# A change to a kernel

A Trainium2 kernel in Tile for eight cores. Each change is traced through the code before it is run; then its result is given, and at the end why.

## The inputs

From the reference program:

~~~python
kernel_name = 'mk_adaln_d1_jaxref_r4_68db62'
~~~

The reference program's inputs, by name, type and shape, before any split over the cores:

~~~text
L0_attn_x: bfloat16 [8, 512, 256]
L0_attn_wq: bfloat16 [256, 256]
L0_attn_wk: bfloat16 [256, 256]
L0_attn_wv: bfloat16 [256, 256]
L0_attn_wgq: bfloat16 [256, 128]
L0_attn_wgk: bfloat16 [256, 128]
L0_attn_wgv: bfloat16 [256, 128]
L0_attn_r_out_w: bfloat16 [128, 256]
L0_attn_gate_local_w: bfloat16 [16, 16]
L0_attn_gate_remote_w: bfloat16 [16, 16]
L0_attn_w_out: bfloat16 [256, 256]
L0_ffn_gate_w: bfloat16 [16, 256]
L0_ffn_w1: bfloat16 [16, 256, 1024]
L0_ffn_w2: bfloat16 [16, 1024, 256]
L0_c: bfloat16 [8, 256]
L0_wmod: bfloat16 [256, 1536]
~~~

## The kernel

This version passes the check below.

~~~python
import numpy as np
import ml_dtypes
from concourse import mybir, bass
from concourse.libnrt import TRN2_NUM_CORES_PER_NODE, PhysicalAddress, get_dma_mask_from_physical, logical_to_physical_core_id
NODE = TRN2_NUM_CORES_PER_NODE
G = [list(range(8))]
BF = mybir.dt.bfloat16
F32 = mybir.dt.float32
I16 = mybir.dt.int16
ALU = mybir.AluOpType
ACTF = mybir.ActivationFunctionType
AX = mybir.AxisListType
CAP = 64
LIMIT = 320.0
NEG = -1.0e9
def input_shard_spec():
    m = ("core_a", "core_b", "hbm")
    return {"L0_attn_x": (m, None, None), "L0_c": (m, None)}
def _consts():
    p = np.arange(128)
    ident = np.eye(128)
    ones = np.ones((128, 128))
    tri = (p[:, None] <= p[None, :]).astype(np.float64)
    j, i = np.arange(128)[:, None], np.arange(64)[None, :]
    base = (j > i) & (j <= i + 64)
    mask1 = np.where(base, 0.0, NEG)
    mask0 = np.where(base & (j >= 64), 0.0, NEG)
    lat, s = (p % 64)[:, None], np.arange(512)[None, :]
    lmask = np.where(lat <= s // 8, 0.0, NEG)
    bm8 = (p[:, None] // 16 == np.arange(8)[None, :]).astype(np.float64)
    gmc = (p[:, None, None] // 16 == (2 * np.arange(4)[None, None, :] + np.arange(2)[None, :, None])).astype(np.float64).reshape(128, 8)
    pool = (p[:, None] // 8 == np.arange(16)[None, :]) * 0.125
    e1024 = np.broadcast_to((1024.0 * np.arange(16))[None, None, :], (128, 4, 16)).reshape(128, 64)
    cb = np.concatenate([ident, mask0, mask1, pool, bm8, gmc, tri, ones, e1024, lmask], axis=1)
    par = (((p[:, None] // 16) % 2) == np.arange(2)[None, :]).astype(np.float64)
    half = ((p[:, None] // 64) == np.arange(2)[None, :]).astype(np.float64)
    e64 = np.broadcast_to((1024.0 * np.arange(16) + 1.0)[None, None, :], (128, 4, 16)).reshape(128, 64)
    sc = 1024.0 * (2 * np.arange(8)[None, :] + p[:, None] // 64) + p[:, None] % 64 + 1.0
    cf = np.concatenate([par, half, e64, sc], axis=1)
    return cb.astype(ml_dtypes.bfloat16), cf.astype(np.float32)
def _iota():
    e2, d, s = np.meshgrid(np.arange(2), np.arange(8), np.arange(64), indexing="ij")
    return (1024 * (2 * d + e2) + s + 1).reshape(1, 1024).astype(np.int16)
def kernel(tc, ins, outs):
    nc = tc.nc
    out = outs[0]
    V, S, P, T = nc.vector, nc.scalar, nc.gpsimd, nc.tensor
    x_d, c_d, wmod_d = ins["L0_attn_x"], ins["L0_c"], ins["L0_wmod"]
    cb_np, cf_np = _consts()
    cb_d = nc.inline_tensor(cb_np, name="cbtab")
    cf_d = nc.inline_tensor(cf_np, name="cftab")
    io_d = nc.inline_tensor(_iota(), name="iotab")
    rk_d = nc.inline_tensor(np.tril(np.ones((8, 8)), -1).astype(np.float32), name="rktab")
    idf_d = nc.inline_tensor(np.concatenate([np.eye(128), np.ones((128, 128))], axis=1).astype(np.float32), name="idftab")
    with (
        tc.sbuf_pool(name="sb", bufs=1) as sb,
        tc.sbuf_pool(name="wk", bufs=3) as wk,
        tc.psum_pool(name="ps", bufs=1) as ps,
        nc.allow_non_contiguous_dma(reason="small column loads"),
    ):
        def psS():
            return ps.tile([128, 512], F32, name="psS", tag="s", bufs=4)
        def psM():
            return ps.tile([128, 512], F32, name="psM", tag="m", bufs=2)
        def psO():
            return ps.tile([128, 512], F32, name="psO", tag="o", bufs=1)
        def psX(shape=(128, 512), dt=F32):
            return ps.tile(list(shape), dt, name="psX", tag="x", bufs=1)
        nhalf = sb.tile([128, 2], F32, name="nhalf")
        V.memset(nhalf[:], -0.5)
        dum = sb.tile([128, 1], F32, name="dum")
        V.memset(dum[:], 0.0)
        wz = sb.tile([128, 512], BF, name="wz")
        V.memset(wz[:], 0.0)
        S.activation(dum[:], dum[:], ACTF.Tanh)
        def warm(n, lhsT, rhs):
            pw = psX()
            for _ in range(n):
                last = T.matmul(pw[:], lhsT=lhsT, rhs=rhs, start=True, stop=True)
            return last
        warm(9, wz[:, 0:128], wz[:])
        x_sb = sb.tile([128, 4, 256], BF, name="x_sb")
        x_v = x_d[0].rearrange("(i p) d -> p i d", p=128)
        nc.sync.dma_start(out=x_sb[:, 0:2], in_=x_v[:, 0:2])
        nc.sync.dma_start(out=x_sb[:, 2:4], in_=x_v[:, 2:4])
        c_col = sb.tile([128, 2], BF, name="c_col")
        nc.scalar.dma_start(out=c_col[:], in_=c_d[0].rearrange("(k p) -> p k", p=128))
        cbt = sb.tile([128, cb_np.shape[1]], BF, name="cbt")
        nc.scalar.dma_start(out=cbt[:, 0:288], in_=cb_d[:, 0:288])
        wmod = sb.tile([128, 2, 1536], BF, name="wmod")
        wmod_v = wmod_d.rearrange("(k p) c -> p k c", p=128)
        nc.sync.dma_start(out=wmod[:, :, 0:512], in_=wmod_v[:, :, 0:512])
        def loadw(name, src, n, eng=nc.sync):
            t = sb.tile([128, 2, n], BF, name=name)
            eng.dma_start(out=t[:], in_=src.rearrange("(k p) c -> p k c", p=128))
            return t
        wq = loadw("wq", ins["L0_attn_wq"], 256)
        wkk = loadw("wkk", ins["L0_attn_wk"], 256)
        cft = sb.tile([128, cf_np.shape[1]], F32, name="cft")
        nc.scalar.dma_start(out=cft[:], in_=cf_d[:, :])
        wv = loadw("wv", ins["L0_attn_wv"], 256)
        wgk = loadw("wgk", ins["L0_attn_wgk"], 128)
        wgq = loadw("wgq", ins["L0_attn_wgq"], 128)
        wgv = loadw("wgv", ins["L0_attn_wgv"], 128)
        gcol = sb.tile([128, 2, 2], BF, name="gcol")
        for gi, gn in enumerate(("L0_attn_gate_local_w", "L0_attn_gate_remote_w")):
            P.dma_start(out=gcol[:, gi, :], in_=ins[gn].rearrange("(a j) d -> (j d) a", a=2))
        P.dma_start(out=cbt[:, 288:], in_=cb_d[:, 288:])
        nc.sync.dma_start(out=wmod[:, :, 512:1536], in_=wmod_v[:, :, 512:1536])
        gw_sb = sb.tile([16, 256], BF, name="gw_sb")
        nc.sync.dma_start(out=gw_sb[:], in_=ins["L0_ffn_gate_w"][:, :])
        wo = sb.tile([128, 2, 256], BF, name="wo")
        for e in range(2):
            nc.sync.dma_start(out=wo[:, e, :], in_=ins["L0_attn_w_out"].rearrange("(g e d) c -> e g d c", e=2, d=16)[e])
        rout = sb.tile([128, 256], BF, name="rout")
        nc.sync.dma_start(out=rout[:], in_=ins["L0_attn_r_out_w"][:, :])
        pid = nc.sync.partition_id()
        iota = sb.tile([128, 1024], I16, name="iota")
        nc.sync.dma_start(out=iota[:], in_=io_d[:, :].to_broadcast([128, 1024]))
        rkm = sb.tile([128, 8], F32, name="rkm")
        nc.sync.dma_start(out=rkm[:], in_=rk_d[bass.ds(pid, 1), :].to_broadcast([128, 8]))
        w1 = sb.tile([128, 2, 2, 1024], BF, name="w1")
        w2 = sb.tile([128, 2, 8, 256], BF, name="w2")
        for e in range(2):
            nc.sync.dma_start(out=w1[:, e], in_=ins["L0_ffn_w1"].rearrange("e (k p) h -> e p k h", p=128)[bass.ds(pid * 2 + e, 1)].rearrange("o p k h -> p (o k) h"))
            nc.sync.dma_start(out=w2[:, e], in_=ins["L0_ffn_w2"].rearrange("e (m p) d -> e p m d", p=128)[bass.ds(pid * 2 + e, 1)].rearrange("o p m d -> p (o m) d"))
        idf = sb.tile([128, 256], F32, name="idf")
        nc.sync.dma_start(out=idf[:], in_=idf_d[:, :])
        o = 0
        def seg(n):
            nonlocal o
            r = cbt[:, o:o + n]
            o += n
            return r
        ident, mask01, poolm, bm8, gmc = seg(128), seg(128), seg(16), seg(8), seg(8)
        tri, onesb, e1024, lmask = seg(128), seg(128), seg(64), seg(512)
        mask1 = mask01[:, 64:128]
        par, half, e1p1, slotcol = cft[:, 0:2], cft[:, 2:4], cft[:, 4:68], cft[:, 68:76]
        hT = sb.tile([128, 2, 576], BF, name="hT")
        V.memset(hT[:, :, 0:64], 0.0)
        KT = sb.tile([128, 2, 576], BF, name="KT")
        V.memset(KT[:, :, 0:64], 0.0)
        Vx = sb.tile([128, 8, 16, 17], BF, name="Vx")
        V.memset(Vx[:, :, :, 16:17], 1.0)
        GVb = sb.tile([128, 4, 2, 17], BF, name="GVb")
        for u in range(2):
            V.memset(GVb[64 * u:64 * u + 64, :, u, 16:17], 1.0)
            V.memset(GVb[64 * u:64 * u + 64, :, 1 - u, 16:17], 0.0)
        def ln_stats(mv, i, src):
            st = wk.tile([128, 6], F32, name="st")
            V.bn_stats(out=st[:], in_=src)
            V.bn_aggr(out=mv[:, i, :], in_=st[:])
        def rstd(mv, rs, lo, hi):
            ve = wk.tile([128, 2], F32, name="ve")
            V.tensor_scalar_add(ve[:, 0:hi - lo], mv[:, lo:hi, 1], 1e-5)
            return P.tensor_tensor(out=rs[:, lo:hi], in0=ve[:, 0:hi - lo], in1=nhalf[:, 0:hi - lo], op=ALU.pow)
        mv1 = sb.tile([128, 4, 2], F32, name="mv1")
        rs1 = sb.tile([128, 4], F32, name="rs1")
        n1 = sb.tile([128, 4, 256], BF, name="n1")
        for u in range(2):
            for i in (2 * u, 2 * u + 1):
                ln_stats(mv1, i, x_sb[:, i, :])
            last_pow = rstd(mv1, rs1, 2 * u, 2 * u + 2)
        for i in range(4):
            lastn = V.tensor_scalar(out=n1[:, i, :], in0=x_sb[:, i, :], scalar1=mv1[:, i, 0:1], scalar2=rs1[:, i:i + 1], op0=ALU.subtract, op1=ALU.mult)
        recvf = [sb.tile([128, 8, 256], BF, name=f"recvf{i}") for i in range(4)]
        with tc.issue_after(last_pow.ins):
            for i in range(4):
                P.memset(recvf[i][:].rearrange("p a b -> p (a b)").bitcast(F32), 0.0)
        sil = sb.tile([128, 2], F32, name="sil")
        S.activation(sil[:], c_col[:], ACTF.Tanh, scale=0.5)
        scol = sb.tile([128, 2], BF, name="scol")
        V.scalar_tensor_tensor(out=sil[:], in0=sil[:], scalar=1.0, in1=c_col[:], op0=ALU.add, op1=ALU.mult)
        V.tensor_scalar_mul(scol[:], sil[:], 0.5)
        modp = psM()
        for idx in range(4):
            for k in range(2):
                lastm = T.matmul(modp[:, idx:idx + 1], lhsT=wmod[:, k, idx * 128:(idx + 1) * 128], rhs=scol[:, k:k + 1], start=(k == 0), stop=(k == 1))
        modc = sb.tile([128, 4], F32, name="modc")
        with tc.issue_after(lastn.ins):
            V.tensor_copy(modc[:, 0:2], modp[:, 0:2])
            V.tensor_scalar_add(modc[:, 2:4], modp[:, 2:4], 1.0)
        with tc.issue_after(lastm.ins):
            warm(3, wz[:, 0:128], wz[:])
        xtp = psX((128, 1024), BF)
        xT = sb.tile([128, 2, 512], BF, name="xT")
        for k in range(2):
            for i in range(4):
                T.transpose(xtp[:, k * 512 + i * 128:k * 512 + (i + 1) * 128], x_sb[:, i, k * 128:(k + 1) * 128], ident)
        S.copy(xT[:].rearrange("p a b -> p (a b)"), xtp[:])
        tps = [ps.tile([128, 512], BF, name="tp", tag="m", bufs=2) for _ in range(2)]
        for i in range(4):
            for c in range(2):
                lastt = T.transpose(tps[c][:, i * 128:(i + 1) * 128], n1[:, i, c * 128:(c + 1) * 128], ident)
        with tc.issue_after(lastt.ins):
            warm(2, wz[:, 0:128], wz[:])
        V.tensor_scalar(out=hT[:, 0, 64:576], in0=tps[0][:], scalar1=modc[:, 2:3], scalar2=modc[:, 0:1], op0=ALU.mult, op1=ALU.add)
        S.activation(hT[:, 1, 64:576], tps[1][:], ACTF.Identity, scale=modc[:, 3:4], bias=modc[:, 1:2])
        QT = sb.tile([128, 2, 512], BF, name="QT")
        Qp = sb.tile([128, 2, 2, 512], BF, name="Qp")
        for a in range(2):
            pq, pk = psS(), psS()
            for k in range(2):
                T.matmul(pq[:], lhsT=wq[:, k, a * 128:(a + 1) * 128], rhs=hT[:, k, 64:576], start=(k == 0), stop=(k == 1))
            S.copy(QT[:, a, :], pq[:])
            for k in range(2):
                T.matmul(pk[:], lhsT=wkk[:, k, a * 128:(a + 1) * 128], rhs=hT[:, k, 64:576], start=(k == 0), stop=(k == 1))
            if a:
                S.copy(KT[:, a, 64:576], pk[:])
            else:
                V.tensor_copy(KT[:, a, 64:576], pk[:])
            for s in range(2):
                V.tensor_scalar(out=Qp[:, a, s, :], in0=QT[:, a, :], scalar1=par[:, s:s + 1], scalar2=None, op0=ALU.mult)
        def vproj(n2):
            pv = psM()
            for h in range(2):
                n = 2 * n2 + h
                for k in range(2):
                    T.matmul(pv[:, h * 256:(h + 1) * 256], lhsT=hT[:, k, n * 64:n * 64 + 128], rhs=wv[:, k, :], start=(k == 0), stop=(k == 1))
            src = pv[:].rearrange("p (n h d) -> p n h d", n=2, d=16)
            dst = Vx[:, 2 * n2:2 * n2 + 2, :, 0:16]
            if n2 % 2 == 0:
                V.tensor_copy(dst, src)
            else:
                S.copy(dst, src)
        pts = {n: [] for n in range(4)}
        def scores(n2, rp):
            sps = [psS(), psS()]
            for u in range(2):
                msk_ap = mask01.rearrange("p (n q) -> p n q", n=2).unsqueeze(2).to_broadcast([128, 2, 4, 64]) if n2 == 0 else mask1.unsqueeze(1).to_broadcast([128, 8, 64])
                T.matmul(sps[u][:], lhsT=ident, rhs=msk_ap, start=True, stop=False)
            for cc in range(4):
                n, a = 2 * n2 + cc // 2, cc % 2
                for u in range(2):
                    r = 2 * rp + u
                    rr = slice(32 * r, 32 * r + 32)
                    T.matmul(sps[u][:, cc * 128:(cc + 1) * 128], lhsT=KT[rr, a, n * 64:n * 64 + 128], rhs=Qp[rr, a, :, n * 64:(n + 1) * 64], start=False, stop=(cc == 3), tile_position=(32 * r, 0))
            for u in range(2):
                pt = wk.tile([128, 2, 2, 2, 64], BF, name="pt", bufs=16)
                S.activation(pt[:].rearrange("p n a s q -> p (n a s q)"), sps[u][:], ACTF.Exp, scale=0.25)
                pts[n2].append(pt)
        def t64(nm, dt=F32):
            return sb.tile([128, 4, 16], dt, name=nm)
        def b16(ap, n=4):
            return ap.unsqueeze(2).to_broadcast([128, n, 16])
        ONb = sb.tile([128, 8, 128], BF, name="ONb")
        lrec = sb.tile([128, 8, 8], F32, name="lrec")
        lgt = sb.tile([128, 8, 8], F32, name="lgt")
        LRT = sb.tile([128, 2, 512], BF, name="LRT")
        x2 = sb.tile([128, 4, 256], F32, name="x2")
        mv2 = sb.tile([128, 4, 2], F32, name="mv2")
        rs2 = sb.tile([128, 4], F32, name="rs2")
        nmr = sb.tile([128, 4], F32, name="nmr")
        n2t = sb.tile([128, 4, 256], BF, name="n2t")
        lg, sl = t64("lg"), t64("sl")
        msk = t64("msk", BF)
        mx = sb.tile([128, 4], F32, name="mx")
        slot = sb.tile([128, 4], F32, name="slot")
        oh = [sb.tile([128, 4, 512], BF, name=f"oh{s}") for s in range(2)]
        def pv_norm(n2):
            po = psO()
            pov = po[:, 0:272].rearrange("p (n j x) -> p n j x", n=2, j=8)
            for r in range(4):
                for u in range(2):
                    for a in range(2):
                        aj = a * 4 + r
                        for s in range(2):
                            T.matmul(pov[s * 64:(s + 1) * 64, u, aj, :], lhsT=pts[n2][r][:, u, a, s, :], rhs=Vx[:, 2 * n2 + u, 2 * aj + s, :], start=True, stop=True)
            sl2 = slice(2 * n2, 2 * n2 + 2)
            V.reciprocal(lrec[:, sl2, :], pov[:, :, :, 16])
            V.tensor_mul(lgt[:, sl2, :], lrec[:, sl2, :], TG[:, 0, sl2, :])
            V.tensor_mul(ONb[:, sl2, :].rearrange("p n (j d) -> p n j d", d=16), pov[:, :, :, 0:16], lgt[:, sl2, :].unsqueeze(3).to_broadcast([128, 2, 8, 16]))
        GwC = sb.tile([128, 2, 2, 2, 4], BF, name="GwC")
        for gi in range(2):
            for a in range(2):
                V.tensor_scalar(out=GwC[:, a, :, gi, :], in0=gmc.rearrange("p (s j) -> p s j", s=2), scalar1=gcol[:, gi, a:a + 1], scalar2=None, op0=ALU.mult)
        php = psO()
        for i in range(4):
            for c in range(2):
                T.matmul(php[:, c * 64 + i * 16:c * 64 + i * 16 + 16], lhsT=n1[:, i, c * 128:(c + 1) * 128], rhs=poolm, start=True, stop=True)
        hp = sb.tile([128, 2, 64], BF, name="hp")
        for c in range(2):
            V.tensor_scalar(out=hp[:, c], in0=php[:, c * 64:c * 64 + 64], scalar1=modc[:, 2 + c:3 + c], scalar2=modc[:, c:c + 1], op0=ALU.mult, op1=ALU.add)
        plcs = {}
        def post_a(i):
            tok = slice(i * 128, (i + 1) * 128)
            tpl = psX() if i in (0, 3) else psS()
            for u in range(2):
                T.matmul(tpl[:, u * 128:(u + 1) * 128], lhsT=ONb[:, 2 * i + u, :], rhs=ident, start=True, stop=False)
                T.matmul(tpl[:, u * 128:(u + 1) * 128], lhsT=RRg[:, 2 * i + u, :], rhs=ident, start=False, stop=True)
            S.copy(LRT[:, :, tok].rearrange("p e (n q) -> p n e q", n=2), tpl[:, 0:256].rearrange("p (n e q) -> p n e q", n=2, e=2))
            px = psX() if i in (0, 3) else psS()
            for e in range(2):
                T.matmul(px[:, 0:256], lhsT=LRT[:, e, tok], rhs=wop[:, e, :], start=(e == 0), stop=False)
            T.matmul(px[:, 0:256], lhsT=ident, rhs=x_sb[:, i, :], start=False, stop=True)
            plc = plcs[i] = psM()
            for k in range(2):
                for hl in range(2):
                    T.matmul(plc[:, 32:48], lhsT=xT[:, k, tok], rhs=gwh[:, k, hl, :], start=(k == 0 and hl == 0), stop=False)
            for e in range(2):
                for hl in range(2):
                    T.matmul(plc[:, 32:48], lhsT=LRT[:, e, tok], rhs=WW[:, e, hl, :], start=False, stop=(e == 1 and hl == 1))
            ln_stats(mv2, i, px[:, 0:256])
            rstd(mv2, rs2, i, i + 1)
            S.copy(x2[:, i, :], px[:, 0:256])
            V.scalar_tensor_tensor(out=nmr[:, i:i + 1], in0=mv2[:, i, 0:1], scalar=-1.0, in1=rs2[:, i:i + 1], op0=ALU.mult, op1=ALU.mult)
            S.activation(n2t[:, i, :], x2[:, i, :], ACTF.Identity, scale=rs2[:, i:i + 1], bias=nmr[:, i:i + 1])
        def post_b(i):
            plc = plcs[i]
            V.scalar_tensor_tensor(out=lg[:, i, :], in0=plc[:, 32:48], scalar=rs2[:, i:i + 1], in1=csb[:], op0=ALU.mult, op1=ALU.add)
            V.reduce_max(out=mx[:, i:i + 1], in_=lg[:, i, :], axis=AX.X)
            V.tensor_scalar(out=msk[:, i, :], in0=lg[:, i, :], scalar1=mx[:, i:i + 1], scalar2=None, op0=ALU.is_ge)
            T.matmul(plc[:, 0:16], lhsT=ident, rhs=e1024[:, 0:16], start=True, stop=False)
            for i2 in range(i):
                T.matmul(plc[:, 0:16], lhsT=onesb, rhs=msk[:, i2, :], start=False, stop=False)
            T.matmul(plc[:, 0:16], lhsT=tri, rhs=msk[:, i, :], start=False, stop=True)
            V.tensor_mul(sl[:, i, :], plc[:, 0:16], msk[:, i, :])
            V.reduce_sum(out=slot[:, i:i + 1], in_=sl[:, i, :], axis=AX.X)
            for s in range(2):
                V.tensor_scalar(out=oh[s][:, i, :], in0=iota[:, s * 512:(s + 1) * 512], scalar1=slot[:, i:i + 1], scalar2=None, op0=ALU.is_equal)
        with tc.manual_schedule(engines={mybir.EngineType.PE}):
            GQT = sb.tile([128, 512], BF, name="GQT")
            pg = psM()
            for k in range(2):
                T.matmul(pg[:], lhsT=wgq[:, k, :], rhs=hT[:, k, 64:576], start=(k == 0), stop=(k == 1))
            S.copy(GQT[:], pg[:])
            pgk = psO()
            for k in range(2):
                T.matmul(pgk[:, 0:64], lhsT=wgk[:, k, :], rhs=hp[:, k, :], start=(k == 0), stop=(k == 1))
            for u in range(2):
                for k in range(2):
                    T.matmul(pgk[64 * u:64 * u + 64, 128:256], lhsT=hp[:, k, :], rhs=wgv[:, k, :], start=(k == 0), stop=(k == 1))
            GKb = sb.tile([128, 2, 64], BF, name="GKb")
            for u in range(2):
                V.tensor_scalar(out=GKb[:, u, :], in0=pgk[:, 0:64], scalar1=par[:, u:u + 1], scalar2=None, op0=ALU.mult)
            for u in range(2):
                V.tensor_scalar(out=GVb[:, :, u, 0:16], in0=pgk[:, 128:256].rearrange("p (q u d) -> p q u d", u=2, d=16)[:, :, u, :], scalar1=half[:, u:u + 1], scalar2=None, op0=ALU.mult)
            vproj(0)
            scores(0, 0)
            scores(0, 1)
            pgt = psX()
            pgt5 = pgt[:, 0:128].rearrange("p (g n a j) -> p g n a j", g=2, n=8, a=2)
            for n in range(8):
                for a in range(2):
                    for s in range(2):
                        T.matmul(pgt5[s * 64:(s + 1) * 64, :, n, a, :], lhsT=QT[:, a, n * 64:(n + 1) * 64], rhs=GwC[:, a, s], start=True, stop=True)
            TG = sb.tile([128, 2, 8, 8], F32, name="TG")
            S.activation(TG[:].rearrange("p g n j -> p (g n j)"), pgt[:, 0:128], ACTF.Tanh, scale=0.5)
            V.tensor_scalar_add(TG[:], TG[:], 1.0)
            modp2 = pgt[:, 128:136]
            for idx in range(6):
                cc0 = (512, 640, 768, 896, 1024, 1152)[idx]
                for k in range(2):
                    T.matmul(modp2[:, idx:idx + 1], lhsT=wmod[:, k, cc0:cc0 + 128], rhs=scol[:, k:k + 1], start=(k == 0), stop=(k == 1))
            modd = sb.tile([128, 6], F32, name="modd")
            V.tensor_copy(modd[:, 0:4], modp2[:, 0:4])
            V.tensor_scalar_add(modd[:, 4:6], modp2[:, 4:6], 1.0)
            sbc, cbc = modd[:, 2:4], modd[:, 4:6]
            scb = sb.tile([128, 2, 128], BF, name="scb")
            V.tensor_copy(scb[:], scol[:].unsqueeze(2).to_broadcast([128, 2, 128]))
            gac = sb.tile([128, 2], F32, name="gac")
            sg2 = sb.tile([128, 2], F32, name="sg2")
            ab2 = sb.tile([128, 2], F32, name="ab2")
            V.scalar_tensor_tensor(out=ab2[:], in0=modd[:, 0:2], scalar=-1.0, in1=modd[:, 0:2], op0=ALU.mult, op1=ALU.max)
            V.tensor_scalar(out=sg2[:], in0=modd[:, 0:2], scalar1=0.0, scalar2=0.5, op0=ALU.is_ge, op1=ALU.subtract)
            V.scalar_tensor_tensor(out=gac[:], in0=ab2[:], scalar=0.25, in1=sg2[:], op0=ALU.max, op1=ALU.mult)
            vproj(1)
            pgg = psX()
            for k in range(2):
                T.matmul(pgg[:, 0:256], lhsT=scb[:, k, :], rhs=wmod[:, k, 512:768], start=(k == 0), stop=(k == 1))
            for k in range(2):
                T.matmul(pgg[:, 256:512], lhsT=scb[:, k, :], rhs=wmod[:, k, 1280:1536], start=(k == 0), stop=(k == 1))
            pgs = sb.tile([128, 512], F32, name="pgs")
            S.copy(pgs[:], pgg[:])
            gg = sb.tile([128, 512], F32, name="gg")
            S.activation(gg[:], pgg[:], ACTF.Abs)
            sgg = sb.tile([128, 512], F32, name="sgg")
            def guard(lo, hi):
                P.tensor_scalar(out=gg[:, lo:hi], in0=gg[:, lo:hi], scalar1=0.25, scalar2=None, op0=ALU.max)
                P.tensor_scalar(out=sgg[:, lo:hi], in0=pgs[:, lo:hi], scalar1=0.0, scalar2=0.5, op0=ALU.is_ge, op1=ALU.subtract)
                P.tensor_mul(gg[:, lo:hi], gg[:, lo:hi], sgg[:, lo:hi])
            wop = sb.tile([128, 2, 256], BF, name="wop")
            guard(0, 256)
            for e in range(2):
                P.tensor_mul(wop[:, e, :], wo[:, e, :], gg[:, 0:256])
            RP = sb.tile([128, 4, 512], BF, name="RP")
            rsp = [psS() for _ in range(4)]
            for q in range(4):
                T.matmul(rsp[q][:], lhsT=ident, rhs=lmask, start=True, stop=False)
            for q in range(4):
                rr = slice(32 * q, 32 * q + 32)
                T.matmul(rsp[q][:], lhsT=GKb[rr].rearrange("p u l -> p (u l)"), rhs=GQT[rr, :], start=False, stop=True, tile_position=(32 * q, 0))
            for q in range(4):
                S.activation(RP[:, q, :], rsp[q][:], ACTF.Exp, scale=0.25)
            gwp = psX((128, 1024), BF)
            for k in range(2):
                T.transpose(gwp[:, k * 16:(k + 1) * 16], gw_sb[:, k * 128:(k + 1) * 128], ident[0:16, 0:16])
            gwf = sb.tile([128, 2, 16], F32, name="gwf")
            gwgf = sb.tile([128, 2, 16], F32, name="gwgf")
            gwr = sb.tile([128, 2, 3, 16], BF, name="gwr")
            gwh = sb.tile([128, 2, 2, 16], BF, name="gwh")
            gwg = sb.tile([128, 2, 2, 16], BF, name="gwg")
            for k in range(2):
                V.tensor_scalar(out=gwf[:, k, :], in0=gwp[:, k * 16:(k + 1) * 16], scalar1=cbc[:, k:k + 1], scalar2=None, op0=ALU.mult)
                V.tensor_scalar(out=gwr[:, k, 2, :], in0=gwp[:, k * 16:(k + 1) * 16], scalar1=sbc[:, k:k + 1], scalar2=None, op0=ALU.mult)
            V.tensor_copy(gwr[:, :, 0, :], gwf[:])
            V.tensor_sub(gwr[:, :, 1, :], gwf[:], gwr[:, :, 0, :])
            woT = sb.tile([128, 2, 2, 128], BF, name="woT")
            for e in range(2):
                for k in range(2):
                    T.transpose(gwp[:, 512 + (e * 2 + k) * 128:512 + (e * 2 + k + 1) * 128], wo[:, e, k * 128:(k + 1) * 128], ident)
            V.tensor_copy(woT[:].rearrange("p e k c -> p (e k c)"), gwp[:, 512:1024])
            scores(1, 0)
            pv_norm(0)
            remt = sb.tile([128, 4, 128], BF, name="remt")
            rrec = sb.tile([128, 4, 8], F32, name="rrec")
            for u in range(2):
                prm = psM()
                for i in range(2):
                    for q in range(4):
                        T.matmul(prm[:, i * 136 + q * 34:i * 136 + q * 34 + 34], lhsT=RP[:, q, (2 * u + i) * 128:(2 * u + i + 1) * 128], rhs=GVb[:, q].rearrange("p h x -> p (h x)"), start=True, stop=True)
                prv = prm[:, 0:272].rearrange("p (i h x) -> p i h x", i=2, h=8)
                V.reciprocal(rrec[:, 2 * u:2 * u + 2, :], prv[:, :, :, 16])
                V.tensor_mul(remt[:, 2 * u:2 * u + 2, :].rearrange("p i (h d) -> p i h d", d=16), prv[:, :, :, 0:16], rrec[:, 2 * u:2 * u + 2, :].unsqueeze(3).to_broadcast([128, 2, 8, 16]))
            scores(1, 1)
            pcs = psX()
            for k in range(2):
                for hl in range(2):
                    T.matmul(pcs[:, 0:16], lhsT=onesb, rhs=gwr[:, k, hl, :], start=(k == 0 and hl == 0), stop=(k == 1 and hl == 1))
            for k in range(2):
                T.matmul(pcs[:, 16:32], lhsT=onesb, rhs=gwr[:, k, 2, :], start=(k == 0), stop=(k == 1))
            csb = sb.tile([128, 16], F32, name="csb")
            V.tensor_copy(csb[:], pcs[:, 16:32])
            V.scalar_tensor_tensor(out=gwf[:], in0=pcs[:, 0:16].unsqueeze(1).to_broadcast([128, 2, 16]), scalar=-1.0 / 256.0, in1=gwf[:], op0=ALU.mult, op1=ALU.add)
            for k in range(2):
                V.tensor_scalar(out=gwgf[:, k, :], in0=gwf[:, k, :], scalar1=gac[:, k:k + 1], scalar2=None, op0=ALU.mult)
            V.tensor_copy(gwh[:, :, 0, :], gwf[:])
            V.tensor_sub(gwh[:, :, 1, :], gwf[:], gwh[:, :, 0, :])
            V.tensor_copy(gwg[:, :, 0, :], gwgf[:])
            V.tensor_sub(gwg[:, :, 1, :], gwgf[:], gwg[:, :, 0, :])
            prt = ps.tile([128, 512], BF, name="prt", tag="m", bufs=2)
            for i in range(4):
                T.transpose(prt[:, i * 128:(i + 1) * 128], remt[:, i, :], ident)
            remL = sb.tile([128, 512], BF, name="remL")
            V.tensor_copy(remL[:], prt[:])
            scores(2, 0)
            vproj(2)
            pv_norm(1)
            routp = sb.tile([128, 2, 128], BF, name="routp")
            P.tensor_copy(routp[:].rearrange("p e (g d) -> p e g d", d=16), rout[:].rearrange("p (g e d) -> p e g d", e=2, d=16))
            RRg = sb.tile([128, 8, 128], BF, name="RRg")
            for u in range(2):
                pr = psM()
                for n4 in range(4):
                    n = 4 * u + n4
                    for s in range(2):
                        T.matmul(pr[s * 64:(s + 1) * 64, n4 * 128:(n4 + 1) * 128], lhsT=remL[:, n * 64:(n + 1) * 64], rhs=routp[:, s, :], start=True, stop=True)
                V.tensor_mul(RRg[:, 4 * u:4 * u + 4].rearrange("p n (j d) -> p n j d", d=16), pr[:].rearrange("p (n j d) -> p n j d", n=4, d=16), TG[:, 1, 4 * u:4 * u + 4, :].unsqueeze(3).to_broadcast([128, 4, 8, 16]))
            pww = pcs[:, 64:128]
            for e in range(2):
                for k in range(2):
                    for hl in range(2):
                        T.matmul(pww[:, e * 16:(e + 1) * 16], lhsT=woT[:, e, k, :], rhs=gwg[:, k, hl, :], start=(k == 0 and hl == 0), stop=(k == 1 and hl == 1))
            WW = sb.tile([128, 2, 2, 16], BF, name="WW")
            pww3 = pww[:, 0:32].rearrange("p (e c) -> p e c", e=2)
            V.tensor_copy(WW[:, :, 0, :], pww3)
            V.tensor_sub(WW[:, :, 1, :], pww3, WW[:, :, 0, :])
            scores(2, 1)
            vproj(3)
            scores(3, 0)
            post_a(0)
            pv_norm(2)
            scores(3, 1)
        post_a(1)
        post_b(0)
        pv_norm(3)
        post_a(2)
        post_b(1)
        post_a(3)
        post_b(2)
        post_b(3)
        pds = [[psS() for c in range(2)] for e in range(2)]
        for i in range(4):
            for e in range(2):
                for c in range(2):
                    lastd = T.matmul(pds[e][c][:], lhsT=n2t[:, i, c * 128:(c + 1) * 128], rhs=oh[e][:, i, :], start=(i == 0), stop=(i == 3))
        recvh = [sb.tile([128, 8, 2, 64], BF, name=f"recvh{e}") for e in range(2)]
        sendh = [sb.tile([128, 8, 2, 64], BF, name=f"sendh{e}") for e in range(2)]
        for e in range(2):
            for c in range(2):
                dst = sendh[e][:, :, c, :]
                src = pds[e][c][:].rearrange("p (r x) -> p r x", r=8)
                if c == 0:
                    lastv = V.tensor_scalar(out=dst, in0=src, scalar1=cbc[:, c:c + 1], scalar2=sbc[:, c:c + 1], op0=ALU.mult, op1=ALU.add)
                else:
                    S.activation(dst, src, ACTF.Identity, scale=cbc[:, c:c + 1], bias=sbc[:, c:c + 1])
        with tc.issue_after(lastd.ins):
            warm(8, wz[:, 0:128], wz[:])
        pct = psX()
        for i in range(4):
            T.matmul(pct[:, 0:16], lhsT=onesb, rhs=msk[:, i, :], start=(i == 0), stop=(i == 3))
        cnt = sb.tile([128, 16], F32, name="cnt")
        S.copy(cnt[:], pct[:, 0:16])
        ex = t64("ex")
        V.tensor_sub(lg[:], lg[:], b16(mx[:]))
        S.activation(ex[:], lg[:], ACTF.Exp)
        cnta = sb.tile([128, 8, 16], F32, name="cnta")
        recvo = sb.tile([128, 8, 256], BF, name="recvo")
        with tc.collective(replica_groups=G, shared_outs=[recvh[0][:], recvh[1][:], cnta[:], recvo[:]] + [t[:] for t in recvf], sems=9) as cc:
            sem = cc.sems
            incs = []
            for e in range(2):
                incs.append(cc.remote_dma_broadcast_einops(recvh[e][:].rearrange("p r c x -> p r (c x)"), sendh[e][:].rearrange("p r c x -> p r (c x)"), remote_sem=sem[1 + e], rearrange="R p S f -> S p R f"))
            inc_c = cc.remote_dma_broadcast_einops(cnta[:], cnt[:], remote_sem=sem[0], repeat="R p f -> S p R f")
            for e in range(2):
                cc.wait_inc(sem[1 + e], incs[e], acquire=[recvh[e][:]])
            cc.wait_inc(sem[0], inc_c, acquire=[cnta[:]])
            guard(256, 512)
            gbh = gg[:, 256:512]
            hid = [sb.tile([128, 8, 512], BF, name=f"hid{e}") for e in range(2)]
            sendo = sb.tile([128, 8, 256], BF, name="sendo")
            inco = []
            for e in range(2):
                for m in range(8):
                    ph = psS()
                    for k in range(2):
                        T.matmul(ph[:], lhsT=w1[:, e, k, m * 128:(m + 1) * 128], rhs=recvh[e][:, :, k, :], start=(k == 0), stop=(k == 1))
                    if m % 2 and e == 1:
                        V.tensor_scalar_max(hid[e][:, m, :], ph[:], 0.0)
                    else:
                        S.activation(hid[e][:, m, :], ph[:], ACTF.Relu)
                for t in range(4):
                    pe = psM()
                    for m in range(8):
                        T.matmul(pe[:, 0:256], lhsT=hid[e][:, m, t * 128:(t + 1) * 128], rhs=w2[:, e, m, :], start=(m == 0), stop=(m == 7))
                    S.copy(sendo[e * 64:(e + 1) * 64, 2 * t, :], pe[0:64, 0:256])
                    V.tensor_copy(sendo[e * 64:(e + 1) * 64, 2 * t + 1, :], pe[64:128, 0:256])
                inco.append(cc.remote_dma_broadcast_einops(recvo[e * 64:(e + 1) * 64], sendo[e * 64:(e + 1) * 64], remote_sem=sem[3 + e], rearrange="R p S f -> S p R f"))
                if e == 0:
                    with tc.issue_after(lastv.ins):
                        diag = sb.tile([128, 4, 128], F32, name="diag")
                        for i in range(4):
                            V.tensor_scalar(out=diag[:, i, :], in0=idf[:, 0:128], scalar1=slot[:, i:i + 1], scalar2=None, op0=ALU.mult)
                        psr = psX()
                        T.matmul(psr[:], lhsT=idf[:, 128:256], rhs=diag[:].rearrange("p i t -> p (i t)"), start=True, stop=True)
                        sr = sb.tile([128, 512], I16, name="sr")
                        V.tensor_copy(sr[:], psr[:])
                        cT = sb.tile([128, 8, 512], BF, name="cT")
                        for kt in range(8):
                            V.tensor_scalar(out=cT[:, kt, :], in0=sr[:], scalar1=slotcol[:, kt:kt + 1], scalar2=None, op0=ALU.is_equal)
                        prob = sb.tile([128, 4], F32, name="prob")
                        V.reduce_sum(out=prob[:], in_=ex[:], axis=AX.X)
                        V.reciprocal(prob[:], prob[:])
                        offm = sb.tile([128, 8, 16], F32, name="offm")
                        V.tensor_mul(offm[:], cnta[:], rkm[:].unsqueeze(2).to_broadcast([128, 8, 16]))
                        offs = sb.tile([128, 16], F32, name="offs")
                        V.reduce_sum(out=offs[:], in_=offm[:].rearrange("p r e -> p e r"), axis=AX.X)
                        V.tensor_sub(offs[:], offs[:], e1p1[:, 0:16])
                        kp = t64("kp")
                        V.tensor_mul(kp[:], msk[:], offs[:].unsqueeze(1).to_broadcast([128, 4, 16]))
                        keep = sb.tile([128, 4], F32, name="keep")
                        V.reduce_sum(out=keep[:], in_=kp[:], axis=AX.X)
                        V.tensor_add(keep[:], keep[:], slot[:])
                        V.tensor_scalar(out=keep[:], in0=keep[:], scalar1=LIMIT, scalar2=2.0, op0=ALU.is_lt, op1=ALU.mult)
                        wgt = sb.tile([128, 4], F32, name="wgt")
                        V.tensor_mul(wgt[:], keep[:], prob[:])
            for e in range(2):
                cc.wait_inc(sem[3 + e], inco[e], acquire=[recvo[e * 64:(e + 1) * 64]])
            fin = [sb.tile([128, 256], BF, name=f"fin{i}") for i in range(4)]
            for i in range(4):
                py = psS()
                for kt in range(8):
                    T.matmul(py[:, 0:256], lhsT=cT[:, kt, i * 128:(i + 1) * 128], rhs=recvo[:, kt, :], start=(kt == 0), stop=(kt == 7))
                tmp = wk.tile([128, 256], F32, name="tmp")
                V.scalar_tensor_tensor(out=tmp[:], in0=py[:, 0:256], scalar=wgt[:, i:i + 1], in1=gbh, op0=ALU.mult, op1=ALU.mult)
                V.tensor_add(fin[i][:], tmp[:], x2[:, i, :])
            for i in range(4):
                for arm in tc.SwitchCoreId([mybir.EngineType.Pool], n=256):
                    me = arm.logical % 8
                    base = arm.logical - me
                    phys = logical_to_physical_core_id(base, arm.node_id_4, trn_type="TRN2")
                    pa = PhysicalAddress.from_phys(phys)
                    mask = get_dma_mask_from_physical(int(arm) % NODE, phys)
                    cc.remote_dma(recvf[i][:, me, :], fin[i][:], remote_sem=sem[5 + i], pid=pa.pnc, routing_id=pa.rid, dma_engine_mask=mask)
                    if me == 0:
                        cc.wait_inc(sem[5 + i], 96, acquire=[recvf[i][:]])
        ov = out.rearrange("r (i p) d -> i p r d", p=128)
        for i in range(4):
            (nc.sync if i % 2 == 0 else nc.scalar).dma_start(out=ov[i], in_=recvf[i][:])
~~~

## The check

Each version is built for the chip and then run in the instruction-level simulator with its race detector on. The run must end, and the outputs must be finite and agree with the reference within bounds. A version can fail by a data race, a semaphore race, a deadlock, NaN or inf, wrong values, a read of memory that it has not written, or a refusal by the build. The simulator fills memory that was never written with NaN and refuses most reads of bytes that still belong to an earlier tile. Tile gives a tile its slot at its first write; tiles of one tag take their slots in the order in which the code first writes them, while other ready work may be reordered; a deadlock over slots is found when the kernel is built.

## Change 1, to the kernel above

~~~diff
--- before.py
+++ after.py
@@ -282,13 +282,15 @@
         for c in range(2):
             V.tensor_scalar(out=hp[:, c], in0=php[:, c * 64:c * 64 + 64], scalar1=modc[:, 2 + c:3 + c], scalar2=modc[:, c:c + 1], op0=ALU.mult, op1=ALU.add)
         plcs = {}
-        def post_a(i):
+        def post_a1(i):
             tok = slice(i * 128, (i + 1) * 128)
             tpl = psX() if i in (0, 3) else psS()
             for u in range(2):
                 T.matmul(tpl[:, u * 128:(u + 1) * 128], lhsT=ONb[:, 2 * i + u, :], rhs=ident, start=True, stop=False)
                 T.matmul(tpl[:, u * 128:(u + 1) * 128], lhsT=RRg[:, 2 * i + u, :], rhs=ident, start=False, stop=True)
             S.copy(LRT[:, :, tok].rearrange("p e (n q) -> p n e q", n=2), tpl[:, 0:256].rearrange("p (n e q) -> p n e q", n=2, e=2))
+        def post_a2(i):
+            tok = slice(i * 128, (i + 1) * 128)
             px = psX() if i in (0, 3) else psS()
             for e in range(2):
                 T.matmul(px[:, 0:256], lhsT=LRT[:, e, tok], rhs=wop[:, e, :], start=(e == 0), stop=False)
@@ -335,10 +337,12 @@
                 V.tensor_scalar(out=GKb[:, u, :], in0=pgk[:, 0:64], scalar1=par[:, u:u + 1], scalar2=None, op0=ALU.mult)
             for u in range(2):
                 V.tensor_scalar(out=GVb[:, :, u, 0:16], in0=pgk[:, 128:256].rearrange("p (q u d) -> p q u d", u=2, d=16)[:, :, u, :], scalar1=half[:, u:u + 1], scalar2=None, op0=ALU.mult)
-            vproj(0)
-            scores(0, 0)
-            scores(0, 1)
             pgt = psX()
+            modp2 = pgt[:, 128:136]
+            for idx in range(6):
+                cc0 = (512, 640, 768, 896, 1024, 1152)[idx]
+                for k in range(2):
+                    T.matmul(modp2[:, idx:idx + 1], lhsT=wmod[:, k, cc0:cc0 + 128], rhs=scol[:, k:k + 1], start=(k == 0), stop=(k == 1))
             pgt5 = pgt[:, 0:128].rearrange("p (g n a j) -> p g n a j", g=2, n=8, a=2)
             for n in range(8):
                 for a in range(2):
@@ -347,11 +351,6 @@
             TG = sb.tile([128, 2, 8, 8], F32, name="TG")
             S.activation(TG[:].rearrange("p g n j -> p (g n j)"), pgt[:, 0:128], ACTF.Tanh, scale=0.5)
             V.tensor_scalar_add(TG[:], TG[:], 1.0)
-            modp2 = pgt[:, 128:136]
-            for idx in range(6):
-                cc0 = (512, 640, 768, 896, 1024, 1152)[idx]
-                for k in range(2):
-                    T.matmul(modp2[:, idx:idx + 1], lhsT=wmod[:, k, cc0:cc0 + 128], rhs=scol[:, k:k + 1], start=(k == 0), stop=(k == 1))
             modd = sb.tile([128, 6], F32, name="modd")
             V.tensor_copy(modd[:, 0:4], modp2[:, 0:4])
             V.tensor_scalar_add(modd[:, 4:6], modp2[:, 4:6], 1.0)
@@ -364,7 +363,65 @@
             V.scalar_tensor_tensor(out=ab2[:], in0=modd[:, 0:2], scalar=-1.0, in1=modd[:, 0:2], op0=ALU.mult, op1=ALU.max)
             V.tensor_scalar(out=sg2[:], in0=modd[:, 0:2], scalar1=0.0, scalar2=0.5, op0=ALU.is_ge, op1=ALU.subtract)
             V.scalar_tensor_tensor(out=gac[:], in0=ab2[:], scalar=0.25, in1=sg2[:], op0=ALU.max, op1=ALU.mult)
+            vproj(0)
+            scores(0, 0)
+            scores(0, 1)
+            gwp = psX((128, 1024), BF)
+            for k in range(2):
+                T.transpose(gwp[:, k * 16:(k + 1) * 16], gw_sb[:, k * 128:(k + 1) * 128], ident[0:16, 0:16])
+            woT = sb.tile([128, 2, 2, 128], BF, name="woT")
+            for e in range(2):
+                for k in range(2):
+                    T.transpose(gwp[:, 512 + (e * 2 + k) * 128:512 + (e * 2 + k + 1) * 128], wo[:, e, k * 128:(k + 1) * 128], ident)
+            gwf = sb.tile([128, 2, 16], F32, name="gwf")
+            gwgf = sb.tile([128, 2, 16], F32, name="gwgf")
+            gwr = sb.tile([128, 2, 3, 16], BF, name="gwr")
+            gwh = sb.tile([128, 2, 2, 16], BF, name="gwh")
+            gwg = sb.tile([128, 2, 2, 16], BF, name="gwg")
+            for k in range(2):
+                V.tensor_scalar(out=gwf[:, k, :], in0=gwp[:, k * 16:(k + 1) * 16], scalar1=cbc[:, k:k + 1], scalar2=None, op0=ALU.mult)
+                V.tensor_scalar(out=gwr[:, k, 2, :], in0=gwp[:, k * 16:(k + 1) * 16], scalar1=sbc[:, k:k + 1], scalar2=None, op0=ALU.mult)
+            V.tensor_copy(gwr[:, :, 0, :], gwf[:])
+            V.tensor_sub(gwr[:, :, 1, :], gwf[:], gwr[:, :, 0, :])
+            V.tensor_copy(woT[:].rearrange("p e k c -> p (e k c)"), gwp[:, 512:1024])
+            RP = sb.tile([128, 4, 512], BF, name="RP")
+            rsp = [psS() for _ in range(4)]
+            for q in range(4):
+                T.matmul(rsp[q][:], lhsT=ident, rhs=lmask, start=True, stop=False)
+            for q in range(4):
+                rr = slice(32 * q, 32 * q + 32)
+                T.matmul(rsp[q][:], lhsT=GKb[rr].rearrange("p u l -> p (u l)"), rhs=GQT[rr, :], start=False, stop=True, tile_position=(32 * q, 0))
+            for q in range(4):
+                S.activation(RP[:, q, :], rsp[q][:], ACTF.Exp, scale=0.25)
+            pv_norm(0)
+            scores(1, 0)
             vproj(1)
+            pcs = psX()
+            for k in range(2):
+                for hl in range(2):
+                    T.matmul(pcs[:, 0:16], lhsT=onesb, rhs=gwr[:, k, hl, :], start=(k == 0 and hl == 0), stop=(k == 1 and hl == 1))
+            for k in range(2):
+                T.matmul(pcs[:, 16:32], lhsT=onesb, rhs=gwr[:, k, 2, :], start=(k == 0), stop=(k == 1))
+            csb = sb.tile([128, 16], F32, name="csb")
+            V.tensor_copy(csb[:], pcs[:, 16:32])
+            V.scalar_tensor_tensor(out=gwf[:], in0=pcs[:, 0:16].unsqueeze(1).to_broadcast([128, 2, 16]), scalar=-1.0 / 256.0, in1=gwf[:], op0=ALU.mult, op1=ALU.add)
+            for k in range(2):
+                V.tensor_scalar(out=gwgf[:, k, :], in0=gwf[:, k, :], scalar1=gac[:, k:k + 1], scalar2=None, op0=ALU.mult)
+            V.tensor_copy(gwh[:, :, 0, :], gwf[:])
+            V.tensor_sub(gwh[:, :, 1, :], gwf[:], gwh[:, :, 0, :])
+            V.tensor_copy(gwg[:, :, 0, :], gwgf[:])
+            V.tensor_sub(gwg[:, :, 1, :], gwgf[:], gwg[:, :, 0, :])
+            scores(1, 1)
+            remt = sb.tile([128, 4, 128], BF, name="remt")
+            rrec = sb.tile([128, 4, 8], F32, name="rrec")
+            for u in range(2):
+                prm = psM()
+                for i in range(2):
+                    for q in range(4):
+                        T.matmul(prm[:, i * 136 + q * 34:i * 136 + q * 34 + 34], lhsT=RP[:, q, (2 * u + i) * 128:(2 * u + i + 1) * 128], rhs=GVb[:, q].rearrange("p h x -> p (h x)"), start=True, stop=True)
+                prv = prm[:, 0:272].rearrange("p (i h x) -> p i h x", i=2, h=8)
+                V.reciprocal(rrec[:, 2 * u:2 * u + 2, :], prv[:, :, :, 16])
+                V.tensor_mul(remt[:, 2 * u:2 * u + 2, :].rearrange("p i (h d) -> p i h d", d=16), prv[:, :, :, 0:16], rrec[:, 2 * u:2 * u + 2, :].unsqueeze(3).to_broadcast([128, 2, 8, 16]))
             pgg = psX()
             for k in range(2):
                 T.matmul(pgg[:, 0:256], lhsT=scb[:, k, :], rhs=wmod[:, k, 512:768], start=(k == 0), stop=(k == 1))
@@ -383,69 +440,15 @@
             guard(0, 256)
             for e in range(2):
                 P.tensor_mul(wop[:, e, :], wo[:, e, :], gg[:, 0:256])
-            RP = sb.tile([128, 4, 512], BF, name="RP")
-            rsp = [psS() for _ in range(4)]
-            for q in range(4):
-                T.matmul(rsp[q][:], lhsT=ident, rhs=lmask, start=True, stop=False)
-            for q in range(4):
-                rr = slice(32 * q, 32 * q + 32)
-                T.matmul(rsp[q][:], lhsT=GKb[rr].rearrange("p u l -> p (u l)"), rhs=GQT[rr, :], start=False, stop=True, tile_position=(32 * q, 0))
-            for q in range(4):
-                S.activation(RP[:, q, :], rsp[q][:], ACTF.Exp, scale=0.25)
-            gwp = psX((128, 1024), BF)
-            for k in range(2):
-                T.transpose(gwp[:, k * 16:(k + 1) * 16], gw_sb[:, k * 128:(k + 1) * 128], ident[0:16, 0:16])
-            gwf = sb.tile([128, 2, 16], F32, name="gwf")
-            gwgf = sb.tile([128, 2, 16], F32, name="gwgf")
-            gwr = sb.tile([128, 2, 3, 16], BF, name="gwr")
-            gwh = sb.tile([128, 2, 2, 16], BF, name="gwh")
-            gwg = sb.tile([128, 2, 2, 16], BF, name="gwg")
-            for k in range(2):
-                V.tensor_scalar(out=gwf[:, k, :], in0=gwp[:, k * 16:(k + 1) * 16], scalar1=cbc[:, k:k + 1], scalar2=None, op0=ALU.mult)
-                V.tensor_scalar(out=gwr[:, k, 2, :], in0=gwp[:, k * 16:(k + 1) * 16], scalar1=sbc[:, k:k + 1], scalar2=None, op0=ALU.mult)
-            V.tensor_copy(gwr[:, :, 0, :], gwf[:])
-            V.tensor_sub(gwr[:, :, 1, :], gwf[:], gwr[:, :, 0, :])
-            woT = sb.tile([128, 2, 2, 128], BF, name="woT")
-            for e in range(2):
-                for k in range(2):
-                    T.transpose(gwp[:, 512 + (e * 2 + k) * 128:512 + (e * 2 + k + 1) * 128], wo[:, e, k * 128:(k + 1) * 128], ident)
-            V.tensor_copy(woT[:].rearrange("p e k c -> p (e k c)"), gwp[:, 512:1024])
-            scores(1, 0)
-            pv_norm(0)
-            remt = sb.tile([128, 4, 128], BF, name="remt")
-            rrec = sb.tile([128, 4, 8], F32, name="rrec")
-            for u in range(2):
-                prm = psM()
-                for i in range(2):
-                    for q in range(4):
-                        T.matmul(prm[:, i * 136 + q * 34:i * 136 + q * 34 + 34], lhsT=RP[:, q, (2 * u + i) * 128:(2 * u + i + 1) * 128], rhs=GVb[:, q].rearrange("p h x -> p (h x)"), start=True, stop=True)
-                prv = prm[:, 0:272].rearrange("p (i h x) -> p i h x", i=2, h=8)
-                V.reciprocal(rrec[:, 2 * u:2 * u + 2, :], prv[:, :, :, 16])
-                V.tensor_mul(remt[:, 2 * u:2 * u + 2, :].rearrange("p i (h d) -> p i h d", d=16), prv[:, :, :, 0:16], rrec[:, 2 * u:2 * u + 2, :].unsqueeze(3).to_broadcast([128, 2, 8, 16]))
-            scores(1, 1)
-            pcs = psX()
-            for k in range(2):
-                for hl in range(2):
-                    T.matmul(pcs[:, 0:16], lhsT=onesb, rhs=gwr[:, k, hl, :], start=(k == 0 and hl == 0), stop=(k == 1 and hl == 1))
-            for k in range(2):
-                T.matmul(pcs[:, 16:32], lhsT=onesb, rhs=gwr[:, k, 2, :], start=(k == 0), stop=(k == 1))
-            csb = sb.tile([128, 16], F32, name="csb")
-            V.tensor_copy(csb[:], pcs[:, 16:32])
-            V.scalar_tensor_tensor(out=gwf[:], in0=pcs[:, 0:16].unsqueeze(1).to_broadcast([128, 2, 16]), scalar=-1.0 / 256.0, in1=gwf[:], op0=ALU.mult, op1=ALU.add)
-            for k in range(2):
-                V.tensor_scalar(out=gwgf[:, k, :], in0=gwf[:, k, :], scalar1=gac[:, k:k + 1], scalar2=None, op0=ALU.mult)
-            V.tensor_copy(gwh[:, :, 0, :], gwf[:])
-            V.tensor_sub(gwh[:, :, 1, :], gwf[:], gwh[:, :, 0, :])
-            V.tensor_copy(gwg[:, :, 0, :], gwgf[:])
-            V.tensor_sub(gwg[:, :, 1, :], gwgf[:], gwg[:, :, 0, :])
+            scores(2, 0)
             prt = ps.tile([128, 512], BF, name="prt", tag="m", bufs=2)
             for i in range(4):
                 T.transpose(prt[:, i * 128:(i + 1) * 128], remt[:, i, :], ident)
             remL = sb.tile([128, 512], BF, name="remL")
             V.tensor_copy(remL[:], prt[:])
-            scores(2, 0)
             vproj(2)
             pv_norm(1)
+            scores(2, 1)
             routp = sb.tile([128, 2, 128], BF, name="routp")
             P.tensor_copy(routp[:].rearrange("p e (g d) -> p e g d", d=16), rout[:].rearrange("p (g e d) -> p e g d", e=2, d=16))
             RRg = sb.tile([128, 8, 128], BF, name="RRg")
@@ -465,18 +468,21 @@
             pww3 = pww[:, 0:32].rearrange("p (e c) -> p e c", e=2)
             V.tensor_copy(WW[:, :, 0, :], pww3)
             V.tensor_sub(WW[:, :, 1, :], pww3, WW[:, :, 0, :])
-            scores(2, 1)
             vproj(3)
             scores(3, 0)
-            post_a(0)
+            post_a1(0)
             pv_norm(2)
             scores(3, 1)
-        post_a(1)
+            post_a2(0)
+            post_a1(1)
+        post_a2(1)
         post_b(0)
         pv_norm(3)
-        post_a(2)
+        post_a1(2)
+        post_a2(2)
         post_b(1)
-        post_a(3)
+        post_a1(3)
+        post_a2(3)
         post_b(2)
         post_b(3)
         pds = [[psS() for c in range(2)] for e in range(2)]
~~~

### Trace

1. The hunks in order.
   - `post_a(i)` becomes `post_a1(i)` (`tpl`, copy to `LRT`) and `post_a2(i)` (`px`, `plc`, `mv2`, `x2`, `n2t`). Tags x or s, then m.
   - `vproj(0)`, `scores(0, 0)` and `scores(0, 1)` move below the `gac` lines, and the six `modp2` columns move above the `pgt5` matmuls. Tag x (`pgt`), m, s.
   - After `gac`: `vproj(0)`, scores of block 0, `gwp` (x) with `woT`, `gwf` and `gwr`, `RP` with four `rsp` (s), `pv_norm(0)` (o), `scores(1, 0)`, `vproj(1)`, `pcs` (x) with `csb`, `gwh` and `gwg`, `scores(1, 1)`, `remt` (m). The retained `pgg = psX()` (x) follows.
   - The old places of those blocks are removed. `scores(2, 0)` moves before `prt`, and `scores(2, 1)` before `routp`.
   - At the end: `post_a1(0)`, `pv_norm(2)`, `scores(3, 1)`, `post_a2(0)`, `post_a1(1)` inside the block; `post_a2(1)` and the split calls for 2 and 3 outside it.

2. The split function. `post_a2` recomputes `tok`; it uses no `tpl`. It reads `LRT[:, e, tok]`, written by `S.copy(LRT[:, :, tok]...` in `post_a1` of the same `i`. For i=0, 1, 2 and 3 every `post_a2(i)` follows `post_a1(i)`. Names `gwh`, `WW`, `wop`, `csb` and `xT` all have writers earlier in the code. The name check closes there.

3. `modp2` before `pgt5`, both in bank `pgt`. Could a `start=True` clear bits of an open group? Column idx=0 runs k=0 with start, then k=1 with stop; idx=1 starts only after that, and so on to idx=5. The `pgt5` matmuls are each `start=True, stop=True`. No group is open when another starts. By the Trainium skill's PSUM page `first_mm` clears bits and not data, so columns 128 to 133 keep their values until `V.tensor_copy(modd[:, 0:4], modp2[:, 0:4])`. Closed.

4. Inputs of the early `gwp` block. `cbc` and `sbc` are slices of `modd`, written by `V.tensor_copy(modd[:, 0:4]...` and `V.tensor_scalar_add(modd[:, 4:6]...` above. `gw_sb` and `wo` are loaded by DMAs near the top. `gwp[:, 0:32]` and `gwp[:, 512:1024]` are written by transposes before their reads, and columns 32 to 511 are never read. These bf16 transposes overwrite and never accumulate, so the bank's bits do not matter. `gwp` takes the x slot after `pgt`, whose last accesses are the Tanh and the two `modd` reads; none of them needs a later TensorE instruction. Closed.

5. Tag s, four slots. `scores(0, 0)` takes two, `scores(0, 1)` two, and the four `rsp` tiles then take all four. Each scores tile is last read by its `Exp`, which depends only on matmuls already issued. All four mask matmuls of `rsp` are written before any `rsp` is read, and four slots suffice. `scores(1, 0)` then waits for the `RP` exps, which need only `rsp` matmuls already in the queue. `GKb` and `GQT` exist before. Closed by `S.activation(RP[:, q, :], rsp[q][:], ...)`.

6. Tag o and the `pts` lists. `pgk` is released after `GVb`. `pv_norm(0)` reads `pts[0][0..3]`, filled by both scores of block 0, plus `Vx[:, 0:2]` from `vproj(0)` and `TG`. `pv_norm(1)` follows `scores(1, 0)`, `scores(1, 1)` and `vproj(1)`. `pv_norm(2)` follows `scores(2, 0)`, `scores(2, 1)` and `vproj(2)`. `pv_norm(3)` follows `scores(3, 1)` and `vproj(3)`. `pt` has 16 slots for 16 tiles. Closed.

7. Tag x, one slot (`tag="x", bufs=1`). The new order of first writes inside the block is `pgt`, `gwp`, `pcs`, `pgg`, `tpl` of `post_a1(0)`, `px` of `post_a2(0)`. The old order was `pgt`, `pgg`, `gwp`, `pcs`, `tpl`, `px`. Does anything access `pcs` after the first write of `pgg`? The unchanged line `pww = pcs[:, 64:128]` sits below the `RRg` loop, and
   `T.matmul(pww[:, e * 16:(e + 1) * 16], lhsT=woT[:, e, k, :], rhs=gwg[:, k, hl, :], ...)`
   writes `pcs` there: 2 x 2 x 2 = 8 matmuls. `WW` is then read from `pww3`. `pww` is a view, not a new tile. In the passing code no `psX()` stood between `pcs = psX()` and those matmuls. Now `pgg = psX()` and its four matmuls do.

8. Could the `pww` matmuls run ahead of `pgg`? Their data, `woT` and `gwg`, are ready without `pgg`, so a free scheduler might. But all these lines stand under `with tc.manual_schedule(engines={mybir.EngineType.PE})`, which keeps TensorE in code order. There, the first `pgg` matmul (`lhsT=scb[:, 0, :]`, `wmod[:, 0, 512:768]`) precedes `scores(2, 0)`, `prt`, `vproj(2)`, `pv_norm(1)`, `scores(2, 1)`, the `RRg` matmuls and only then `pww`.
   - `pgg`'s first write waits for the only x slot, held by `pcs`.
   - `pcs` is released when all its accessors are done, the eight `pww` matmuls and the `WW` reads included.
   - Those matmuls stand behind `pgg` on TensorE.
   The three waits form a cycle, whatever the timing of the other engines.

9. Might it instead appear as a stale access to `pcs`? That would need the slot handed to `pgg` while `pcs` still has uses. The release depends on every accessor, so the slot is not handed over; the wait stays unmet.

10. Tag m, two slots. The `prm` tiles are read by Vector before `prt` needs a slot; `prt` is read by the `remL` copy; `pr` and `vproj(3)` follow. `plc` of block 0 is first written in `post_a2(0)`, and no other m tile is written after it within the block. Outside, `plc` 1 takes the second slot, `post_b(0)` ends the first, and `plc` 2 takes that. Closed by `post_b(0)` standing before `post_a2(2)`.

11. The tail on x and s: `tpl(0)` is read by `S.copy(LRT...)` before `px(0)` is written. `post_a1(1)` takes an s tile, read by its copy. `guard(0, 256)` and `wop` stand before `post_a2(0)`, and GpSimd reads only `pgs`, `gg`, `sgg` and `wo`, all in SBUF. No further cycle.

12. Weighing: the only fault found is the cycle of steps 7 and 8, certain on every schedule, since TensorE order is fixed and the tag has one slot. It is met when the kernel is built, before any value is computed. The forecast is a deadlock over the x slot between `pgg` and `pcs`.

Verdict before the run: it deadlocks (chance of passing: 3 in 100).

### Result

The version deadlocked.

~~~text
concourse.bass_interp.DeadlockException: Deadlock detected!
Tile psX_582 (needed by I-583, InstMatmult from kernel.py::427) is waiting for a slot of tag 'x' of pool 'ps' (bufs=1); all of that tag's slots are held by psX_526.
If the tiles on a line above must be live at the same time, raise bufs= for their tag or give some of them another tag.
Core 0, ins I-584, InstMatmult from kernel.py::427 deadlocked waiting for instruction I-583, InstMatmult from kernel.py::427 to start in instruction I-584
Core 0, ins I-585, InstMatmult from kernel.py::429 deadlocked waiting for instruction I-584, InstMatmult from kernel.py::427 to start in instruction I-585
Core 0, ins I-586, InstMatmult from kernel.py::429 deadlocked waiting for instruction I-585, InstMatmult from kernel.py::429 to start in instruction I-586
Core 0, ins I-586, InstMatmult from kernel.py::429 deadlocked waiting for instruction I-584, InstMatmult from kernel.py::427 to start in instruction I-586
Core 0, ins I-588, InstTensorCopy from kernel.py::431 deadlocked waiting for instruction I-584, InstMatmult from kernel.py::427 to complete in instruction I-588
Core 0, ins I-588, InstTensorCopy from kernel.py::431 deadlocked waiting for instruction I-586, InstMatmult from kernel.py::429 to complete in instruction I-588
Core 0, ins I-590, InstActivation from kernel.py::433 deadlocked waiting for instruction I-584, InstMatmult from kernel.py::427 to complete in instruction I-590
Core 0, ins I-590, InstActivation from kernel.py::433 deadlocked waiting for instruction I-586, InstMatmult from kernel.py::429 to complete in instruction I-590
Core 0, ins I-590, InstActivation from kernel.py::433 deadlocked waiting for instruction I-588, InstTensorCopy from kernel.py::431 to start in instruction I-590
Core 0, ins I-593, InstTensorScalarPtr from kernel.py::436 deadlocked waiting for instruction I-590, InstActivation from /opt
~~~

## Trying a fix

Step 8 found it: psX_582 is the `pgg` tile, needed by its first matmul, I-583 at line 427, and psX_526 is `pcs`, held for the `pww` matmuls queued behind. Giving `pww` its own x tile ends the use of `pcs` before `pgg` and keeps the new order.

~~~diff
--- before.py
+++ after.py
@@ -460,5 +460,5 @@
                         T.matmul(pr[s * 64:(s + 1) * 64, n4 * 128:(n4 + 1) * 128], lhsT=remL[:, n * 64:(n + 1) * 64], rhs=routp[:, s, :], start=True, stop=True)
                 V.tensor_mul(RRg[:, 4 * u:4 * u + 4].rearrange("p n (j d) -> p n j d", d=16), pr[:].rearrange("p (n j d) -> p n j d", n=4, d=16), TG[:, 1, 4 * u:4 * u + 4, :].unsqueeze(3).to_broadcast([128, 4, 8, 16]))
-            pww = pcs[:, 64:128]
+            pww = psX()
             for e in range(2):
                 for k in range(2):
~~~

The last readers of `pcs` become `csb` and `gwf`, which need only matmuls issued before `pgg`. The x order is then `pgt`, `gwp`, `pcs`, `pgg`, `pww`, `tpl`, `px`; each tile's uses end before the next first write on TensorE. Both `pww` groups start with `start=True`, one after the other, and columns 0 to 31 are all written before `WW` reads them. Tags keep their counts. The main risk left is a second fault hidden by the build's stop. Chance of passing: 93 in 100.

The patched version passed the check.

The run confirms that no slot cycle is left and that the hidden second fault feared in the forecast does not show; it does not show behaviour on a chip, where the patched version was not run. The patch cures the fault and keeps every move of the change. It gives up any start of the `pww` matmuls before the `pgs` and `gg` reads are done. Placing the `pww` and `WW` lines above `pgg = psX()` is another place to mend, which was not run.

## Why change 1 failed

The one-slot rule decides the case: a tile keeps its slot until its last access, and an access through a view counts as one. The code gives the single slot as `tag="x", bufs=1`, and the message confirms that the next tile of the tag waits for it.

In the starting kernel `pgg` stood before `pcs`, and no `psX()` came between `pcs` and `pww`, so the long life of `pcs` held up no TensorE instruction that its own last matmuls had to follow.

On a chip. The build stops while the instructions are being ordered, so no program exists and nothing reaches a chip.

The trace in hindsight. Steps 7 and 8 decided it: the changed order of first writes on tag x, then `pww` as a late access of `pcs`. Recounted, the 4 `pgg` matmuls, the 8 `pww` matmuls and the 16 `pt` tiles hold.

Step 8's claim that the manual schedule "keeps TensorE in code order" rested on reading the option's name. The message, in which I-584, I-585 and I-586 each wait for the matmul before it to start, agrees with it. The result also settles step 9's doubt: the slot was not handed over early.

The patched version passes with every move of the change in place, which supports the closings on tags s, m and o and on the split `post_a`.

To carry over. When a block that takes a tile of a single-slot tag is moved in a manually ordered TensorE stream, follow every view of the tile already holding that slot down to its last access; a slice such as `pww = pcs[:, 64:128]` keeps the slot held past the newly placed tile.
